# A change to a kernel

A Trainium2 kernel in Tile. Each change is traced through the code before it is run; then its result is given, and at the end why.

## The inputs

From the reference program:

~~~python
kernel_name = 'mk_conv_preact_d4_conv_nchw128_4a3cc7'
~~~

The reference program's inputs, by name, type and shape:

~~~text
x: float32 [8, 128, 64, 64]
L0_conv_conv_w: float32 [64, 64, 3, 3]
L0_conv_conv_b: float32 [64]
L0_conv_expand_w: float32 [64, 128]
L0_conv_concat_w: float32 [128, 64]
L0_conv_concat_b: float32 [64]
L0_conv_ln_g: float32 [64]
L0_conv_ln_b: float32 [64]
L0_conv_in_w: float32 [64, 256]
L0_conv_in_b: float32 [256]
L0_conv_conv1d_w: float32 [3, 128]
L0_conv_conv1d_b: float32 [128]
L0_conv_xproj_w: float32 [128, 36]
L0_conv_dt_w: float32 [4, 128]
L0_conv_dt_b: float32 [128]
L0_conv_A_log: float32 [128, 16]
L0_conv_D_ssm: float32 [128]
L0_conv_out_w: float32 [128, 64]
L0_conv_out_b: float32 [64]
L1_conv_w_down: float32 [128, 128, 9]
L1_conv_w_up: float32 [128, 128, 9]
L1_conv_w_right: float32 [128, 128, 9]
L1_conv_w_left: float32 [128, 128, 9]
L2_conv_w1: float32 [128, 128, 5, 1]
L2_conv_w3: float32 [128, 1, 3, 1]
L2_conv_w4: float32 [128, 3, 1, 8]
L3_conv_offset_w: float32 [27, 128, 3, 3]
L3_conv_offset_b: float32 [27]
L3_conv_dcn_w: float32 [128, 128, 3, 3]
L3_conv_dcn_b: float32 [128]
L3_conv_gamma: float32 [128]
L3_conv_beta: float32 [128]
~~~

## The kernel

This version passes the check below. Parts that the changes do not touch are left out, as marked.

~~~python
from contextlib import ExitStack
import numpy as np
import concourse.bass as bass
import concourse.tile as tile
from concourse import mybir
from concourse._compat import with_exitstack
from concourse.masks import make_identity
F32 = mybir.dt.float32
I32 = mybir.dt.int32
AF = mybir.ActivationFunctionType
ALU = mybir.AluOpType
PSUM = bass.MemoryType.PSUM
DRAM = bass.MemoryType.DRAM
P = 128
B, C, H, W = 8, 128, 64, 64
HW = H * W
NB2 = B // 2
GC, D, DI, N, R, KC = 64, 64, 128, 16, 4, 3
T = 512
TR = T // W
NCH = HW // T
READY = 16 * (NB2 * HW // (2 * T)) + 26
GOT = 6
KK = 9
SIDE = H + 3
DEEP = H + 4
NT = HW // P
@with_exitstack
def conv_preact_kernel(ctx: ExitStack, tc: tile.TileContext, a: dict, out: bass.AP):
# ... lines 30 to 32 left out
    const = ctx.enter_context(tc.tile_pool(name="const", bufs=1))
    dram = ctx.enter_context(tc.tile_pool(name="dram", bufs=1, space=DRAM))
    ident = const.tile([P, P], F32, name="ident")
    make_identity(nc, ident)
    gmat = const.tile([P, P], F32, name="gmat")
# ... lines 38 to 47 left out
    eps = const.tile([P, 1], F32, name="eps")
    nc.gpsimd.memset(eps, 1e-5)
    x1d = [dram.tile([C, HW], F32, name=f"x1d{b}") for b in range(B)]
    x2d = [dram.tile([C, HW], F32, name=f"x2d{b}") for b in range(B)]
    od = [dram.tile([C, HW], F32, name=f"od{b}") for b in range(B)]
    x3d = [dram.tile([C, HW], F32, name=f"x3d{b}") for b in range(B)]
    cd = [dram.tile([P, T], F32, name=f"cd{c}") for c in range(B * HW // (4 * T))]
    tables = [dram.tile([SIDE * DEEP, 2 * C], F32, name=f"table{b}") for b in range(B)]
    norm1 = const.tile([P, B, 2], F32, name="norm1")
    norm2 = {}
    with tc.tile_pool(name="x", bufs=1) as xp, tc.tile_pool(name="l1w", bufs=1) as wd, tc.tile_pool(
        name="l1ps", bufs=1, space=PSUM
    ) as pl:
        X = xp.tile([P, HW, NB2], F32, name="X")
# ... lines 62 to 73 left out
        st = const.tile([P, B * NCH, 6], F32, name="bn_st")
        with tc.tile_pool(name="l2w", bufs=1) as wp, tc.tile_pool(name="l2", bufs=2) as w2, tc.tile_pool(
            name="l3", bufs=2
        ) as w3, tc.tile_pool(name="l2ps", bufs=2, space=PSUM) as p2, tc.tile_pool(
            name="l3ps", bufs=3, space=PSUM
        ) as p3, tc.manual_schedule():
            st2 = [const.tile([P, NCH, 6], F32, name=f"st2_{b}") for b in range(B)]
            one = propagate(tc, a, wd, pl, X)
            next(one)
            for part in exchange(tc, w3, x1d, x2d, norm1, X, st2):
                if part >= 1:
                    next(one)
                    next(one)
            two = Layer2(tc, a, ident, gmat, eps, x2d, x3d, tables, norm2, wp, w2, p2)
            three = Layer3(tc, a, ident, tables, od, st, wp, w3, p3)
            def norm_of(b):
                n = group_norm(tc, w2, p2, gmat, eps, st2[b], "l2a")
                keep = const.tile([P, 2], F32, name=f"norm2_{b}")
                for i in range(2):
                    nc.vector.tensor_copy(keep[:, i : i + 1], n[i])
                norm2[b] = keep[:, 0:1], keep[:, 1:2]
            for b in range(NB2):
                norm_of(b)
            late = residual(tc, w3, x1d, x2d, X, st2, norm_of)
            plans = {}
            for b in range(B):
                for when, what in sorted(two.plan(b).items()):
                    n = b * two.TICKS + when
                    if b == NB2:
                        n = (b + 1) * two.TICKS - (two.TICKS - 5 - when) // 2
                    plans.setdefault(n, []).extend(what)
            last = NB2 * two.TICKS + 30
            for n in range(min(plans), (B + 1) * two.TICKS):
                b, i = n // two.TICKS - 1, n % two.TICKS
                if b >= 0:
                    three.tick(b, i, two.done[b], 2 if n < last else 0)
                for f in plans.pop(n, ()):
                    f()
# ... lines 112 to 114 left out
                elif n < last:
                    if n % 3:
                        next(one, None)
                else:
                    if n == last:
                        run(one)
                        three.bank = pl
                    if n < last + 12 or n % 3 == 0:
                        if next(late, True) and not three.more:
                            size = 3 * 4 * C
                            flat = X.rearrange("p h b -> p (h b)")
                            for i in range(HW * NB2 // size):
                                piece = flat[:, i * size : (i + 1) * size]
                                three.more.append(piece.rearrange("p (k q c) -> p k q c", k=3, c=C))
# ... lines 129 to 133 left out
def borders(tc, X, tables):
    nc = tc.nc
    zero = X[0:DEEP, HW - C // NB2 :, :].rearrange("p h b -> p (h b)")
    nc.vector.memset(zero, 0.0)
    for b in range(B):
# ... lines 139 to 148 left out
def layer0(tc, a, ident, gmat, x_in, x1d, cd, norm1, X, pl):
    nc = tc.nc
    CH = 2 * T
    CR = CH // W
    NCK = HW // CH
    with ExitStack() as ctx:
        wp = ctx.enter_context(tc.tile_pool(name="l0w", bufs=1))
        temps = ExitStack()
        tp = temps.enter_context(tc.tile_pool(name="l0t", bufs=1))
        pu = ctx.enter_context(tc.tile_pool(name="l0u", bufs=1, space=PSUM))
        py = ctx.enter_context(tc.tile_pool(name="l0y", bufs=1, space=PSUM))
        pg = ctx.enter_context(tc.tile_pool(name="l0g", bufs=2, space=PSUM))
        def load(name, shape, *parts, pool=wp):
            t = pool.tile(shape, F32, name=name)
            for sl, src in parts:
                nc.sync.dma_start(t[sl], src)
            return t
        early_x = X.rearrange("p h b -> p (h b)")[:, 0:HW]
        for i in range(4):
            part = slice(i * HW // 4, (i + 1) * HW // 4)
            nc.sync.dma_start(early_x[:, part], x_in[0][:, part])
        ALL, LO, HI = slice(0, P), slice(0, 64), slice(64, P)
        both = lambda src: ((LO, src), (HI, src))
# ... lines 172 to 191 left out
        a_neg = wp.tile([P, 8, 2], F32, name="a_neg")
# ... lines 193 to 196 left out
        with tc.manual_schedule():
            nc.vector.tensor_add(out_b, out_b, concat_b)
            eps = wp.tile([P, 1], F32, name="eps0")
            nc.gpsimd.memset(eps, 1e-5)
            def ps_g(name):
                return pg.tile([P, T], F32, tag="g", name=name)
            avg = wp.tile([P, P], F32, name="avg")
            xa = wp.tile([P, CR + 2, W], F32, name="xa")
# ... lines 205 to 209 left out
            ec = wp.tile([D, D], F32, name="ec")
            nc.vector.tensor_copy(ec, ps[LO, 0:D])
            row = wp.tile([D, 1], F32, name="row")
            nc.vector.reduce_sum(row, ec, axis=mybir.AxisListType.X)
            nc.vector.tensor_scalar_mul(row, row, -1.0 / D)
            ecc = wp.tile([D, D], F32, name="ecc")
# ... lines 216 to 218 left out
            cbc = wp.tile([P, 1], F32, name="cbc")
# ... lines 220 to 227 left out
            w_k = wp.tile([P, KC, DI], F32, name="w_k")
# ... lines 229 to 231 left out
            b_xc = wp.tile([DI, KC], F32, name="b_xc")
# ... lines 233 to 238 left out
            w_dt = wp.tile([DI, DI], F32, name="w_dt")
            nc.vector.tensor_copy(w_dt, ps[:, 0:DI])
            w_bc = wp.tile([DI, 4, 32], F32, name="w_bc")
# ... lines 242 to 247 left out
            n_of = tp.tile([P, 32], F32, name="n_of")
# ... lines 249 to 251 left out
            m_bc = wp.tile([P, 16, 8], F32, name="m_bc")
            nc.vector.tensor_copy(m_bc, n_of[:, 0:8].unsqueeze(1).to_broadcast([P, 16, 8]))
            m_bc = m_bc.rearrange("p d n -> p (d n)")
            m_y = wp.tile([P, 2, 32], F32, name="m_y")
# ... lines 256 to 265 left out
            w2 = ctx.enter_context(tc.tile_pool(name="l0", bufs=2))
            def norm_at(when, st, gm, rs, name):
                box = {}
                def gather():
                    mv = box["mv"] = w2.tile([P, 2], F32, name=f"mv_{name}")
                    nc.vector.bn_aggr(mv, st().rearrange("p a s -> p (a s)"))
                def mean():
                    mv = box["mv"]
                    ps = ps_g("ps_gn")
                    nc.tensor.matmul(ps[:, 0:1], lhsT=gmat, rhs=mv[:, 0:1], start=True, stop=True)
                    nc.vector.tensor_copy(gm, ps[:, 0:1])
                    dm = box["dm"] = w2.tile([P, 3], F32, name=f"{name}_dm")
                    nc.vector.tensor_sub(dm[:, 0:1], mv[:, 0:1], gm)
                    nc.vector.scalar_tensor_tensor(
                        dm[:, 1:2], dm[:, 0:1], dm[:, 0:1], mv[:, 1:2], ALU.mult, ALU.add
                    )
                def variance():
                    dm = box["dm"]
                    ps = ps_g("ps_gv")
                    nc.tensor.matmul(ps[:, 0:1], lhsT=gmat, rhs=dm[:, 1:2], start=True, stop=True)
                    nc.vector.tensor_copy(dm[:, 2:3], ps[:, 0:1])
                    variances.append((dm[:, 2:3], rs))
                for i, f in enumerate((gather, mean, variance)):
                    at(when + i, f)
            def negate():
                nc.scalar.activation(a_neg, a_neg, AF.Exp)
                nc.vector.tensor_scalar_mul(a_neg, a_neg, -1.0)
            total = B * NCK
            norm0 = {}
            S = {}
            events, first = {}, {}
            variances = []
            def logs(halves):
                for e, ln in halves:
                    nc.scalar.activation(ln, e, AF.Ln, bias=1.0)
                for v, _ in variances:
                    nc.scalar.activation(v, v, AF.Ln, bias=eps)
                nc.scalar.preload_act_table_set("exp_and_others")
                for v, rs in variances:
                    nc.scalar.activation(rs, v, AF.Exp, scale=-0.5)
                variances.clear()
            def at(when, what):
                events.setdefault(when, []).append(what)
            def ahead(when, what):
                first.setdefault(when, []).append(what)
            def plan_stats(b, t0, gap):
                st = w2.tile([P, 8, 6], F32, name="st0")
                n0 = norm0.setdefault(b, {})
                own = w2.tile([P, 4], F32, name="norm0", bufs=B)
                def part(i):
                    xs = w2.tile([P, T], F32, name="x_st", bufs=1)
                    nc.sync.dma_start(xs, x_in[b][:, i * T : (i + 1) * T])
                    at_next = lambda: nc.vector.bn_stats(st[:, i, :], xs)
                    return at_next
                n0["gm"], n0["rs"], n0["shift"] = (own[:, i : i + 1] for i in range(3))
                def shift():
                    nc.vector.scalar_tensor_tensor(n0["shift"], n0["gm"], -1.0, n0["rs"], ALU.mult, ALU.mult)
                def scale():
                    for name, w in (("ecc", ecc), ("ec", ec)):
                        own = n0[name] = w2.tile([D, 2, D], F32, name=f"{name}_b")
                        nc.vector.tensor_scalar_mul(own, w.unsqueeze(1).to_broadcast([D, 2, D]), n0["rs"][LO])
                def fold():
                    gm = n0["gm"]
                    for name, bias in (("ecc", cbc), ("ec", out_b)):
                        own = n0[name]
                        ps = ps_g("ps_fold")
                        nc.tensor.matmul(
                            ps[:, 0:1], lhsT=own.rearrange("p i d -> p (i d)"), rhs=gm[LO], start=True, stop=True
                        )
                        n0[name, "b"] = w2.tile([P, 1], F32, name=f"{name}_bias")
                        nc.vector.tensor_sub(n0[name, "b"], bias, ps[:, 0:1])
                def own_part(i):
                    nc.vector.bn_stats(st[:, i, :], early_x[:, i * T : (i + 1) * T])
                for i in range(8):
                    if b == 0:
                        at(t0 + gap * i, lambda i=i: own_part(i))
                        continue
                    box = {}
                    at(t0 + gap * i, lambda i=i, box=box: box.update(f=part(i)))
                    at(t0 + gap * i + gap - 1, lambda box=box: box["f"]())
                norm_at(t0 + 8 * gap, lambda: st, n0["gm"], n0["rs"], "n0")
                at(t0 + 8 * gap + 20, shift)
                at(64 * b - 42, scale)
                at(64 * b - 41, fold)
            def plan_chunk(c):
                b, g = c // NCK, c % NCK
                r0 = g * CR
                t0 = 16 * c
                s = S[c] = {}
                lo, hi = max(0, r0 - 1), min(H, r0 + CR + 1)
                first = lo - (r0 - 1)
                rows = slice(first, first + hi - lo)
                n0 = norm0.setdefault(b, {})
                def load_x():
                    nc.sync.dma_start(
                        xa[LO, 0:CR, :], x_in[b][LO, g * CH : (g + 1) * CH].rearrange("p (r w) -> p r w", w=W)
                    )
                def t_product():
                    n0 = norm0[b]
                    ps = ps_g("ps_t")
                    for h, sl in enumerate((LO, HI)):
                        nc.tensor.matmul(ps[sl, :], lhsT=n0["ecc"][:, 0, :], rhs=xa[LO, 8 * h : 8 * h + 8, :], start=True, stop=True)
                    q = s["q"] = w2.tile([P, KC - 1 + T], F32, name="q")
                    s["sq"] = w2.tile([P, T], F32, name="sq", bufs=1)
                    nc.scalar.activation(s["sq"], ps, AF.Square, bias=n0["ecc", "b"])
                    nc.scalar.activation(q[:, KC - 1 :], ps, AF.Identity, bias=n0["ecc", "b"])
                def t_var():
                    ps = ps_g("ps_var")
                    nc.tensor.matmul(ps, lhsT=avg, rhs=s["sq"], start=True, stop=True)
                    nc.scalar.copy(s["sq"], ps)
                    variances.append((s["sq"], s["sq"]))
                def t_norm():
                    q = s["q"]
                    if g == 0:
                        nc.gpsimd.memset(q[LO, 0 : KC - 1], 0.0)
                    nc.gpsimd.tensor_mul(q[:, KC - 1 :], q[:, KC - 1 :], s["sq"])
                def t_edge():
                    q = s["q"]
                    if g:
                        nc.scalar.copy(q[LO, 0 : KC - 1], S[c - 1]["q"][HI, T:])
                    nc.scalar.copy(q[HI, 0 : KC - 1], q[LO, T:])
                def xs_product():
                    q = s["q"]
                    s["xc"] = w2.tile([DI, 2, T], F32, name="xc", bufs=3)
                    ps = [ps_g("ps_x") for _ in range(2)]
                    for k in range(KC):
                        for h, sl in enumerate((LO, HI)):
                            nc.tensor.matmul(
                                ps[h], lhsT=w_k[sl, k, :], rhs=q[sl, k : k + T], start=(k == 0), stop=(k == KC - 1)
                            )
                    for h in range(2):
                        edge = KC - 1 if g == 0 and h == 0 else 0
                        x = s["xc"][:, h]
                        nc.scalar.activation(x[:, edge:], ps[h][:, edge:], AF.Silu, bias=b_xc[:, 2:3])
                        for i in range(edge):
                            nc.scalar.activation(x[:, i : i + 1], ps[h][:, i : i + 1], AF.Silu, bias=b_xc[:, i : i + 1])
                def z_product():
                    q = s["q"]
                    s["zs"] = w2.tile([DI, 2, T], F32, name="zs")
                    ps = [ps_g("ps_z") for _ in range(2)]
                    for h, sl in enumerate((LO, HI)):
                        nc.tensor.matmul(ps[h], lhsT=in_w[sl, DI:], rhs=q[sl, KC - 1 :], start=True, stop=True)
                    for h in range(2):
                        nc.scalar.activation(s["zs"][:, h], ps[h], AF.Silu, bias=in_b[:, 1:2])
                def v_product(h):
                    if h == 0:
                        for name in ("e", "rv", "w"):
                            s[name] = w2.tile([DI, 2, T], F32, name=name, bufs=1)
                    ps = ps_g("ps_v")
                    nc.tensor.matmul(ps, lhsT=w_dt, rhs=s["xc"][:, h], start=True, stop=True)
                    nc.scalar.activation(s["e"][:, h], ps, AF.Abs, bias=dt_b)
                    nc.scalar.activation(s["rv"][:, h], ps, AF.Relu, bias=dt_b)
                def v_exp():
                    e, w = s["e"], s["w"]
                    nc.scalar.activation(e, e, AF.Exp, scale=-1.0)
                    nc.scalar.activation(w, e, AF.Identity, bias=1.0)
                    nc.scalar.activation(w, w, AF.Identity, bias=1.0, scale=-1.0)
                def v_round():
                    nc.gpsimd.tensor_add(s["w"], s["e"], s["w"])
                def v_log():
                    logs([(s["e"], s["e"])])
                def v_sum(h, part):
                    w = s["w"][:, h]
                    if part == 0:
                        for name in ("dt", "u"):
                            s[name, h] = w2.tile([DI, T], F32, name=name)
                        nc.gpsimd.tensor_add(w, w, s["e"][:, h])
                        nc.gpsimd.tensor_add(s["dt", h], w, s["rv"][:, h])
                    else:
                        nc.gpsimd.tensor_mul(s["u", h], s["dt", h], s["xc"][:, h])
                def bc_product(h):
                    ps = ps_g("ps_bc")
                    nc.tensor.matmul(ps, lhsT=w_bc, rhs=s["xc"][:, h], start=True, stop=True)
                    s["bc", h] = w2.tile([P, T], F32, name="bc", bufs=1)
                    nc.scalar.copy(s["bc", h], ps)
                def spread(h, j, to):
                    rows = slice(32 * j, 32 * j + 32)
                    nc.tensor.matmul(to, lhsT=m_bc[rows], rhs=s["bc", h][rows], start=True, stop=True)
                def c_spread(h):
                    s["C", h] = w2.tile([P, 2, T], F32, name="C")
                    ps = [ps_g("ps_C") for _ in range(2)]
                    for k in range(2):
                        spread(h, k, ps[k])
                    for k in range(2):
                        nc.scalar.copy(s["C", h][:, k], ps[k])
                def b_spread(h):
                    s["B", h] = pu.tile([P, 2, T], F32, name="B_ps")
                    for k in range(2):
                        spread(h, 2 + k, s["B", h][:, k])
                def y_gate(h):
                    y = s["y", h] = s["xc"][:, h]
                    nc.vector.scalar_tensor_tensor(y, y, d_ssm, s["ps_y", h], ALU.mult, ALU.add)
                def y_mul(h):
                    y = s["y", h]
                    nc.gpsimd.tensor_mul(y, y, s["zs"][:, h])
                def load_again():
                    s["xr"] = w2.tile([P, CR + 2, W], F32, name="xr", bufs=1)
                    nc.sync.dma_start(s["xr"][:, rows, :], x_in[b].rearrange("p (r w) -> p r w", w=W)[:, lo:hi, :])
                def normalize():
                    n0 = norm0[b]
                    nc.scalar.activation(
                        xa[HI, rows, :], s["xr"][HI, rows, :], AF.Identity, bias=n0["shift"][HI], scale=n0["rs"][HI]
                    )
                taps = [4] + [k for k in range(9) if k != 4]
                def conv_taps(ks, r0=r0, own=s):
                    if 4 in ks:
                        own["ps_c"] = ps_g("ps_c") if own is s else pl.tile([P, T], F32, tag="ps_l1", name="ps_e")
                    for k in ks:
                        dy, dx = k // 3 - 1, k % 3 - 1
                        for h, sl in enumerate((HI, LO)):
                            q0 = r0 + 8 * h
                            o0, o1 = max(0, -(q0 + dy)), min(TR, H - q0 - dy)
                            c0, c1 = max(0, -dx), min(W, W - dx)
                            nc.tensor.matmul(
                                own["ps_c"].rearrange("p (r w) -> p r w", w=W)[sl, o0:o1, c0:c1],
                                lhsT=conv[HI, k, :],
                                rhs=xa[HI, 1 + 8 * h + o0 + dy : 1 + 8 * h + o1 + dy, c0 + dx : c1 + dx],
                                start=(k == 4), stop=(k == taps[-1]),
                            )
                    if taps[-1] in ks and own is s:
                        for h, sl in enumerate((HI, LO)):
                            nc.scalar.activation(
                                s["res"][HI, h], s["ps_c"][sl], AF.Relu, bias=conv_b[sl]
                            )
                def y_product():
                    n0 = norm0[b]
                    s["res"] = w2.tile([P, 2, T], F32, name="res", bufs=1)
                    ps = ps_g("ps_o")
                    x = s["xr"][LO, 1 : 1 + CR, :].rearrange("p (h r) w -> p h (r w)", h=2)
                    for h, sl in enumerate((LO, HI)):
                        nc.tensor.matmul(ps[sl], lhsT=n0["ec"][:, 0, :], rhs=x[:, h], start=True, stop=False)
                    for h, sl in enumerate((LO, HI)):
                        nc.tensor.matmul(ps[sl], lhsT=out_w, rhs=s["y", h], start=False, stop=True)
                    for h, sl in enumerate((LO, HI)):
                        nc.scalar.activation(s["res"][LO, h], ps[sl], AF.Relu, bias=n0["ec", "b"][sl])
                def out_add():
                    res = s["res"]
                    xr = s["xr"][:, 1 : 1 + CR, :].rearrange("p r w -> p (r w)")
                    res = res.rearrange("p h t -> p (h t)")
                    nc.gpsimd.tensor_add(res, res, xr)
                def keep_x():
                    nc.scalar.copy(X[:, g * CH : (g + 1) * CH, b], s["res"].rearrange("p h t -> p (h t)"))
                def norm_x(part):
                    if part == 0:
                        n0["shift1"] = w2.tile([P, 1], F32, name="shift1")
                        nc.vector.scalar_tensor_tensor(
                            n0["shift1"], norm1[:, b, 0:1], -1.0, norm1[:, b, 1:2], ALU.mult, ALU.mult
                        )
                    v = X[:, part * CH : (part + 1) * CH, b]
                    nc.scalar.activation(v, v, AF.Identity, bias=n0["shift1"], scale=norm1[:, b, 1:2])
                early = {}
                eb = b + NB2
                def early_load():
                    nc.sync.dma_start(
                        xa[HI, rows, :], x_in[eb].rearrange("p (r w) -> p r w", w=W)[HI, lo:hi, :]
                    )
                def early_norm():
                    v, n1 = xa[HI, rows, :], norm0[eb]
                    nc.scalar.activation(v, v, AF.Identity, bias=n1["shift"][HI], scale=n1["rs"][HI])
                def early_relu():
                    early["out"] = w2.tile([P, T], F32, tag="bc", name="early", bufs=1)
                    nc.scalar.activation(early["out"], early["ps_c"], AF.Relu, bias=conv_b)
                def early_store():
                    nc.sync.dma_start(cd[c], early["out"])
                def conv_load():
                    for h, sl in enumerate((HI, LO)):
                        nc.sync.dma_start(s["res"][HI, h], cd[c - total // 2][sl])
                def out_store():
                    nc.sync.dma_start(x1d[b][:, g * CH : (g + 1) * CH], s["res"].rearrange("p h t -> p (h t)"))
                def out_stats():
                    if g == 0:
                        s["st"] = w2.tile([P, 8, 6], F32, name="st1")
                    else:
                        s["st"] = S[c - 1]["st"]
                    for h in range(2):
                        nc.vector.bn_stats(s["st"][:, 2 * g + h, :], s["res"][:, h])
                def also(f, *args):
                    return lambda: f(*args)
                def exps():
                    nc.scalar.preload_act_table_set("exp_and_others")
                beside = c > total // 2
                s["z"] = z_product
                at(t0 - 40, load_x)
                at(t0 - 31 + beside, t_product)
                at(t0 - 30 + beside, t_var)
                if c == 0:
                    at(t0 - 45, also(logs, []))
                    at(t0 - 29, also(logs, []))
                at(t0 - 27, t_norm)
                at(t0 - 25, t_edge)
                if beside:
                    at(t0 - 22, S[c - 1]["z"])
                    ahead(t0 - 21, xs_product)
                    ahead(t0 - 21, exps)
                else:
                    at(t0 - 21, xs_product)
                    if c:
                        at(t0 - 21, S[c - 1]["z"])
                    at(t0 - 21, exps)
                if c == total - 1:
                    at(t0 - 5, z_product)
                    at(t0 - 5, exps)
                for h in range(2):
                    at(t0 - 18 + (2 if beside else 1) * h, also(v_product, h))
                    for part in range(2):
                        at(t0 - 10 + 6 * h + part, also(v_sum, h, part))
                    at(t0 - 3 - beside + 8 * h, also(bc_product, h))
                    at(t0 - 1 + 8 * h, also(c_spread, h))
                    (ahead if beside else at)(t0 + (0 if beside else -1) + 8 * h, also(b_spread, h))
                    at(t0 + 11 + 8 * h, also(y_gate, h))
                at(t0 + 14, also(y_mul, 0))
                at(t0 + 20, also(y_mul, 1))
                at(t0 - 16, v_exp)
                at(t0 - 14, v_round)
                at(t0 - 12, v_log)
                at(t0 + 14, load_again)
                at(t0 + 22, y_product)
                if b < NB2:
                    at(t0 + 20, normalize)
                    for j in range(3):
                        at(t0 + 24 + j, also(conv_taps, taps[3 * j : 3 * j + 3]))
                    at(t0 + 27, early_load)
                    at(t0 + 30, early_norm)
                    for j, ks in enumerate((taps[0:3], taps[3:5], taps[5:7], taps[7:9])):
                        at(t0 + 31 + j, also(conv_taps, ks, r0, early))
                    at(t0 + 34, early_relu)
                    at(t0 + 35, early_store)
                else:
                    at(t0 + 22, conv_load)
                at(t0 + 27, out_add)
                at(t0 + 29, out_store)
                at(t0 + 29, out_stats)
                if b < NB2:
                    at(t0 + 30, keep_x)
                if g == NCK - 1:
                    norm_at(t0 + 32, lambda: s["st"], norm1[:, b, 0:1], norm1[:, b, 1:2], "n1")
                    if b < NB2:
                        for part in range(4):
                            at(t0 + 38 + part, also(norm_x, part))
            def where(i):
                return i // 16, i // 8 % 2, i % 8
            steps = {}
            def step_spread(i, name):
                c, h, q = where(i)
                d0 = where_d(q)
                to = w2.tile([P, T], F32, name=f"{name}_s", bufs=3)
                steps.setdefault(i, {})[name] = to
                nc.sync.dma_start(to, S[c][name, h][d0 : d0 + 16].unsqueeze(1).to_broadcast([16, 8, T]))
            def step_decay(i):
                c, h, q = where(i)
                da = steps[i]["da"] = w2.tile([P, 2, T], F32, name="da", bufs=3)
                for k in range(2):
                    nc.scalar.activation(da[:, k], steps[i]["dt"], AF.Exp, scale=a_neg[:, q, k : k + 1])
            def step_scan(i):
                c, h, q = where(i)
                s, st = S[c], steps[i]
                if q == 0:
                    s["carry", h] = w2.tile([P, 8, 2], F32, name="carry")
                ub = pu.tile([P, 2, T], F32, name="ub_ps")
                nc.vector.tensor_mul(ub, st["u"].unsqueeze(1).to_broadcast([P, 2, T]), s["B", h])
                hb = st["hb"] = w2.tile([P, 2, T], F32, name="hb", bufs=7)
                for k in (0, 1):
                    if h:
                        start = s["carry", 0][:, q, k : k + 1]
                    elif c % NCK:
                        start = S[c - 1]["carry", 1][:, q, k : k + 1]
                    else:
                        start = 0.0
                    nc.vector.tensor_tensor_scan(hb[:, k, :], st["da"][:, k, :], ub[:, k, :], start, ALU.mult, ALU.add)
            def step_weigh(i):
                c, h, q = where(i)
                hb = steps[i]["hb"]
                nc.gpsimd.tensor_copy(S[c]["carry", h][:, q, :], hb[:, :, T - 1])
                nc.gpsimd.tensor_mul(hb, hb, S[c]["C", h])
            def round_sum(i):
                c, h, q = where(i)
                if q == 0:
                    S[c]["ps_y", h] = py.tile([DI, T], F32, name="ps_y")
                for k in range(2):
                    for j in range(4):
                        nc.tensor.matmul(
                            S[c]["ps_y", h][32 * j : 32 * j + 32, :],
                            lhsT=m_y[:, q // 4, :],
                            rhs=steps[i + j]["hb"][:, k, :],
                            start=(q == 0 and k == 0), stop=(q == 4 and k == 1),
                        )
            n_steps = 16 * total
            for c in range(total):
                plan_chunk(c)
                if c % NCK == 0:
                    b = c // NCK
                    if b == 0:
                        plan_stats(b, -72, 1)
                        at(-42, negate)
                    else:
                        plan_stats(b, 64 * b - 92 if b < NB2 else 64 * (b - NB2) - 26, 4)
            for i in range(min(events), n_steps + 60):
                for what in first.pop(i, ()):
                    what()
                if 0 <= i - 1 < n_steps:
                    step_weigh(i - 1)
                if 0 <= i + 2 < n_steps:
                    step_decay(i + 2)
                if 0 <= i < n_steps:
                    step_scan(i)
                if 0 <= i + 3 < n_steps:
                    step_spread(i + 3, "u")
                if 0 <= i + 5 < n_steps:
                    step_spread(i + 5, "dt")
                if i % 4 == 1 and 0 <= i - 5 < n_steps:
                    round_sum(i - 5)
                for what in events.pop(i, ()):
                    what()
                yield i
            logs([])
def run(thread):
    for _ in thread:
        pass
def exchange(tc, pool, x1d, x2d, norm1, X, st2):
    nc = tc.nc
    shift = pool.tile([P, NB2], F32, name="shift", bufs=1)
    for i in range(NB2):
        gm, rs = norm1[:, NB2 + i, 0:1], norm1[:, NB2 + i, 1:2]
        nc.vector.scalar_tensor_tensor(shift[:, i : i + 1], gm, -1.0, rs, ALU.mult, ALU.mult)
    def load(queue, b0, g):
        pair = pool.tile([P, 3, T], F32, tag="got", name="pair", bufs=GOT)
        for i in range(2):
            queue.dma_start(pair[:, i], x1d[b0 + i][:, g * T : (g + 1) * T])
        return pair
    ahead = [load(nc.sync, b0, 0) for b0 in (0, 2)]
    for g in range(NCH):
        s = slice(g * T, (g + 1) * T)
        new = [load(nc.scalar, b0, g) for b0 in (4, 6)]
        old, ahead = ahead, []
        for b in range(NB2):
            x = old[b // 2][:, b % 2]
            (nc.vector if b % 2 else nc.gpsimd).tensor_add(x, x, X[:, s, b])
        if g + 1 < NCH:
            ahead = [load(nc.sync, b0, g + 1) for b0 in (0, 2)]
        for b in range(NB2):
            x = old[b // 2][:, b % 2]
            nc.sync.dma_start(x2d[b][:, s], x)
            nc.vector.bn_stats(st2[b][:, g, :], x)
        for i in range(NB2):
            rs = norm1[:, NB2 + i, 1:2]
            nc.scalar.activation(X[:, s, i], new[i // 2][:, i % 2], AF.Identity, bias=shift[:, i : i + 1], scale=rs)
        yield g
def residual(tc, pool, x1d, x2d, X, st2, norm_of):
    nc = tc.nc
    tiles = {}
    def load(n):
        b, g = NB2 + n // NCH, n % NCH
        tiles[n] = pool.tile([P, T], F32, name="res")
        nc.sync.dma_start(tiles[n], x1d[b][:, g * T : (g + 1) * T])
    def add(n):
        b, g = NB2 + n // NCH, n % NCH
        s = slice(g * T, (g + 1) * T)
        nc.vector.tensor_add(tiles[n], tiles[n], X[:, s, b - NB2])
        nc.vector.bn_stats(st2[b][:, g, :], tiles[n])
    def store(n):
        b, g = NB2 + n // NCH, n % NCH
        nc.sync.dma_start(x2d[b][:, g * T : (g + 1) * T], tiles[n])
        if g == NCH - 1:
            norm_of(b)
    total = NB2 * NCH
    for n in range(total + 2):
        if 0 <= n - 2 < total:
            store(n - 2)
        if n < total:
            load(n)
        if 0 <= n - 1 < total:
            add(n - 1)
        yield
def propagate(tc, a, wp, psum, X):
    nc = tc.nc
    K, PAD = 9, 4
    names = ("w_down", "w_up", "w_right", "w_left")
    for i, name in enumerate(names):
        w = wp.tile([P, K, P], F32, name="w_dir")
        nc.sync.dma_start(w, a[name])
        yield
        v = X.rearrange("p (h w) b -> p h w b" if i < 2 else "p (h w) b -> p w h b", w=W)
        reverse = i % 2
        for s in range(1, H):
            cur = H - 1 - s if reverse else s
            prev = cur + 1 if reverse else cur - 1
            ps = psum.tile([P, W, NB2], F32, tag="ps_l1", name="ps_l1")
            for k in [PAD] + [k for k in range(K) if k != PAD]:
# ... lines 754 to 763 left out
def group_norm(tc, pool, psum, gmat, eps, st, tag):
    nc = tc.nc
    mv = pool.tile([P, 2], F32, name="gn_mv")
    nc.vector.bn_aggr(mv, st.rearrange("p a s -> p (a s)"))
    ps = psum.tile([P, T], F32, tag=tag, name="gn_ps")
    nc.tensor.matmul(ps[:, 0:1], lhsT=gmat, rhs=mv[:, 0:1], start=True, stop=True)
    n = pool.tile([P, 4], F32, name="gn", bufs=4)
    gm, rs, shift, dm = (n[:, i : i + 1] for i in range(4))
    nc.vector.tensor_copy(gm, ps[:, 0:1])
    nc.vector.tensor_sub(dm, mv[:, 0:1], gm)
# ... lines 774 to 776 left out
    nc.vector.reciprocal(rs, rs)
    nc.vector.scalar_tensor_tensor(shift, gm, -1.0, rs, ALU.mult, ALU.mult)
    return rs, shift
class Layer2:
    TICKS = 96
    def __init__(self, tc, a, ident, gmat, eps, x2d, x3d, tables, norm2, wp, w2, pp):
# ... lines 783 to 786 left out
        self.w1 = wp.tile([P, 5, P], F32, name="w1")
        nc.sync.dma_start(self.w1, a["w1"])
        self.w3 = wp.tile([P, 3], F32, name="w3")
        nc.sync.dma_start(self.w3, a["w3"])
        w4s = wp.tile([P, 3, 8], F32, name="w4s")
        nc.sync.dma_start(w4s, a["w4"])
        self.w4 = wp.tile([P, 3, P], F32, name="w4")
# ... lines 794 to 798 left out
        self.offw = wp.tile([P, KK, 32], F32, name="offw")
        nc.vector.memset(self.offw, 0.0)
        nc.sync.dma_start(self.offw[:, :, 0 : 3 * KK], a["offset_w"])
        self.offb = wp.tile([P, 1], F32, name="offb")
# ... lines 803 to 805 left out
        base_i = w2.tile([P, NT, 3, 3, 2], I32, tag="fi", name="base_i", bufs=1)
# ... lines 807 to 816 left out
        self.base = wp.tile([P, NT, 2 * KK], F32, name="base")
        nc.vector.tensor_copy(self.base, base_i.rearrange("p t i j c -> p t (i j c)"))
        self.x3h = wp.tile([P, H // 2 + 2, W], F32, name="x3h")
        nc.vector.memset(self.x3h, 0.0)
        edge = wp.tile([P, 1], F32, name="edge")
        nc.vector.tensor_add(edge, ident[:, W - 1 : W], ident[:, P - 1 : P])
        self.inside = wp.tile([P, 1], F32, name="inside")
        nc.vector.tensor_scalar(self.inside, edge, -1.0, 1.0, ALU.mult, ALU.add)
        self.done = {}
    def plan(self, b):
        nc, w2, pp = self.nc, self.w2, self.pp
        events = {}
        def at(when, f, *args):
            events.setdefault(when, []).append(lambda: f(*args))
        rows = lambda ap: ap.rearrange("p (r w) -> p r w", w=W)
        x2_rows, x3_rows = rows(self.x2d[b]), rows(self.x3d[b])
        S = {}
        def x2_load(g):
            lo, hi = max(0, g * TR - 1), min(H, g * TR + TR + 3)
            S["x2", g] = w2.tile([P, TR + 4, W], F32, name="x2")
            at_ = lo - (g * TR - 1)
            nc.sync.dma_start(S["x2", g][:, at_ : at_ + hi - lo, :], x2_rows[:, lo:hi, :])
            S["in", g] = lo, hi, at_
        def x2_norm(g):
            rs, shift = self.norm2[b]
            lo, hi, at_ = S["in", g]
            S["xn", g] = w2.tile([P, TR + 4, W], F32, name="xn2", bufs=1)
            sl = slice(at_, at_ + hi - lo)
            nc.scalar.activation(S["xn", g][:, sl, :], S["x2", g][:, sl, :], AF.Identity, bias=shift, scale=rs)
        def t1_product(g):
            r0 = g * TR
            first, last = (r0 + 1 if g else 0), min(H, r0 + TR + 1)
            t1 = S["t1", g] = w2.tile([P, TR + 2, W], F32, name="t1")
            if g == 0:
                nc.vector.memset(t1[:, 0, :], 0.0)
            else:
                nc.scalar.copy(t1[:, 0:2, :], S["t1", g - 1][:, TR : TR + 2, :])
            if last < r0 + TR + 1:
                nc.vector.memset(t1[:, TR + 1, :], 0.0)
            for a0, a1 in ([(0, 1)] if g == 0 else []) + [(r0 + 1, last)]:
                ps = pp.tile([P, TR, W], F32, tag="l2a", name="ps_t1")
# ... lines 858 to 870 left out
        def t4_product(g):
            ps = S["t4", g] = pp.tile([P, TR, W], F32, tag="l2b", name="ps_t4", bufs=1)
            for k in (1, 0, 2):
                dx = 2 * (k - 1)
                c0, c1 = max(0, -dx), min(W, W - dx)
                nc.tensor.matmul(
                    ps[:, :, c0:c1],
                    lhsT=self.w4[:, k, :],
                    rhs=S["xn", g][:, 1 : 1 + TR, c0 + dx : c1 + dx],
                    start=(k == 1),
                    stop=(k == 2),
                )
        def t3_start(g):
            acc = S["acc", g] = pp.tile([P, TR, W], F32, tag="l2a", name="ps_t3")
            nc.scalar.activation(acc, S["t1", g][:, 0:TR, :], AF.Identity, scale=self.w3[:, 0:1])
        def t3_gate(g):
            acc, t1, t4 = S["acc", g], S["t1", g], S["t4", g]
            nc.vector.scalar_tensor_tensor(acc, t1[:, 1 : 1 + TR, :], self.w3[:, 1:2], acc, ALU.mult, ALU.add)
            t3 = w2.tile([P, TR, W], F32, name="t3")
            nc.vector.scalar_tensor_tensor(t3, t1[:, 2 : 2 + TR, :], self.w3[:, 2:3], acc, ALU.mult, ALU.add)
            nc.vector.tensor_mul(t4, t3, t4)
            nc.vector.tensor_add(t3, S["x2", g][:, 1 : 1 + TR, :], t4)
            S["x3", g] = t3.rearrange("p r w -> p (r w)")
            nc.sync.dma_start(self.x3d[b][:, g * T : (g + 1) * T], S["x3", g])
        def x3_stats(g):
            if g == 0:
                S["st"] = w2.tile([P, NCH, 6], F32, name="st3")
            nc.vector.bn_stats(S["st"][:, g, :], S["x3", g])
        def x3_norm_stats():
            S["n3"] = group_norm(self.tc, w2, pp, self.gmat, self.eps, S["st"], "l2a")
        HR = H // 2
        def x3_load(u):
            r0 = u * HR
            lo, hi = max(0, r0 - 1), min(H, r0 + HR + 1)
            S["x3h"] = self.x3h
            S["at"] = slice(lo - (r0 - 1), hi - (r0 - 1))
            nc.sync.dma_start(S["x3h"][:, S["at"], :], x3_rows[:, lo:hi, :])
        def x3_norm():
            rs, shift = S["n3"]
            v = S["x3h"][:, S["at"], :]
            nc.scalar.activation(v, v, AF.Identity, bias=shift, scale=rs)
        def tokens(u, g, slot):
            tab = self.tables[b].rearrange("(x y) (s c) -> x y s c", y=DEEP, c=C)
            x3 = S["x3h"].rearrange("p r w -> p (r w)")
            ps = pp.tile([P, 4, P], F32, tag="l2a", name="ps_tok")
# ... lines 916 to 918 left out
            if slot == 0:
                S["tok"] = w2.tile([P, 4, 2, C], F32, name="tok")
# ... lines 921 to 932 left out
        def offsets(ks, u):
            if 4 in ks:
                S["off"] = pp.tile([P, TR, W], F32, tag="l2b", name="ps_off", bufs=1)
# ... lines 936 to 949 left out
        def offsets_out(u):
            omc = w2.tile([P, T], F32, name="omc", bufs=1)
            nc.scalar.activation(omc, S["off"].rearrange("p r w -> p (r w)"), AF.Identity, bias=self.offb)
            ps = pp.tile([P, 4, 4, 32], F32, tag="l2a", name="ps_om")
# ... lines 954 to 957 left out
            if u == 0:
                S["om"] = w2.tile([P, NT, 3 * KK], F32, name="om", bufs=1)
# ... lines 960 to 962 left out
        def yx(ap):
            v = ap.rearrange("p t (k c) -> p t k c", c=2)
            return v[:, :, :, 0], v[:, :, :, 1]
        def tile18(name):
            return w2.tile([P, NT, 2 * KK], F32, name=name, bufs=1)
        def positions():
            pos = S["pos"] = S["om"][:, :, 0 : 2 * KK]
            nc.vector.tensor_add(pos, pos, self.base)
            nc.vector.tensor_scalar(pos, pos, -2.0, float(H), ALU.max, ALU.min)
            S["mask"] = S["om"][:, :, 2 * KK :]
            nc.scalar.activation(S["mask"], S["mask"], AF.Sigmoid)
        def floors():
            fi = w2.tile([P, NT, 2 * KK], I32, name="fi", bufs=1)
            nc.vector.tensor_copy(fi, S["pos"])
            fl = S["fl"] = tile18("fl")
            nc.vector.tensor_copy(fl, fi)
            up = S["up"] = tile18("up")
            nc.vector.tensor_tensor(up, fl, S["pos"], ALU.is_gt)
            nc.vector.tensor_sub(fl, fl, up)
        def fractions():
            nc.vector.tensor_sub(S["pos"], S["pos"], S["fl"])
            nc.vector.tensor_scalar(S["up"], S["pos"], -1.0, 1.0, ALU.mult, ALU.add)
            S["wgt"] = w2.tile([P, NT, KK, 4], F32, name="wgt")
            S["idx"] = w2.tile([P, NT, KK], I32, name="idx")
            fy, fx = yx(S["fl"])
            lin = S["lin"] = w2.tile([P, NT, KK], F32, name="lin", bufs=1)
            nc.vector.scalar_tensor_tensor(lin, fx, float(DEEP), fy, ALU.mult, ALU.add)
            nc.vector.tensor_scalar_add(S["idx"], lin, float(2 * DEEP + 2))
        def weights(dy):
            lo, hi = S["up"], S["pos"]
            nc.vector.tensor_mul(S["lin"], S["mask"], yx((lo, hi)[dy])[0])
            for dx, w in enumerate((lo, hi)):
                nc.vector.tensor_mul(S["wgt"][:, :, :, 2 * dy + dx], S["lin"], yx(w)[1])
            if dy:
                self.done[b] = S["idx"], S["wgt"]
# ... lines 998 to 1025 left out
class Layer3:
    PAIR, G3, WT = 2, 3, 16
    def __init__(self, tc, a, ident, tables, od, st, wp, w2, pp):
        nc = self.nc = tc.nc
        self.ident, self.tables, self.od, self.st = ident, tables, od, st
        self.w2, self.pp = w2, pp
        self.dcn_w = wp.tile([P, KK, P], F32, name="dcn_w")
        nc.sync.dma_start(self.dcn_w, a["dcn_w"])
        self.dcn_b = wp.tile([P, 1], F32, name="dcn_b")
        nc.sync.dma_start(self.dcn_b, a["dcn_b"])
        self.bank = self.wps = None
        self.more, self.turns = [], 0
        self.late = {}
        self.n = 0
    def later(self, ticks, f, *args):
        self.late.setdefault(self.n + ticks, []).append(lambda: f(*args))
    def fetch(self, b, t, k0, idx):
# ... lines 1043 to 1045 left out
        if at_ < GOT:
            got = self.w2.tile([P, G3, 4, C], F32, name="got", bufs=GOT)
        else:
            got = self.more[at_ - GOT]
        for k in range(G3):
# ... lines 1051 to 1057 left out
    def weigh(self, b, t, k0, wgt, got, sums):
        nc, G3 = self.nc, self.G3
        if k0 == 0 and t % self.WT == 0:
            self.wps = None
            if self.bank is not None:
                self.wps = self.bank.tile([P, self.WT, KK, 3], F32, tag="ps_l1", name="wps")
                nc.scalar.copy(self.wps, wgt[:, t : t + self.WT, :, 0:3])
        if k0 == 0 and t % self.PAIR == 0:
            self.samp = self.w2.tile([P, KK, self.PAIR * P], F32, name="samp")
        w = wgt[:, t, k0 : k0 + G3, 0:3] if self.wps is None else self.wps[:, t % self.WT, k0 : k0 + G3, :]
        nc.vector.tensor_mul(
            got[:, :, 0:3, :], got[:, :, 0:3, :], w.unsqueeze(3).to_broadcast([P, G3, 3, C])
# ... lines 1070 to 1075 left out
        self.later(2, self.turn, got, sums, self.samp, k0, t % self.PAIR * P)
        if k0 + G3 == KK and t % self.PAIR == self.PAIR - 1:
            self.later(4, self.convolve, b, t + 1 - self.PAIR, self.samp)
    def sum(self, got, sums):
        for n in range(sums):
            q = 2 - n
            self.nc.vector.tensor_add(got[:, :, 0:q, :], got[:, :, 0:q, :], got[:, :, q : 2 * q, :])
    def turn(self, got, sums, samp, k0, col):
        nc, parts = self.nc, 4 >> sums
        ps = self.pp.tile([P, self.G3, P], F32, name="ps_s")
        for k in range(self.G3):
            for q in range(parts):
                nc.tensor.matmul(
                    ps[:, k, :], lhsT=got[:, k, q, :], rhs=self.ident, is_transpose=True,
                    start=(q == 0), stop=(q == parts - 1),
                )
        self.later(1, self.keep, ps, samp, k0, col)
    def keep(self, ps, samp, k0, col):
        self.nc.scalar.copy(samp[:, k0 : k0 + self.G3, col : col + P], ps)
    def convolve(self, b, t0, samp):
        nc, N2 = self.nc, self.PAIR * P
        ps = self.pp.tile([P, N2], F32, name="ps_o", bufs=1)
        for k in range(KK):
            nc.tensor.matmul(
                ps, lhsT=self.dcn_w[:, k, :], rhs=samp[:, k, :], start=(k == 0), stop=(k == KK - 1)
            )
        self.later(1, self.bias, b, t0, ps)
    def bias(self, b, t0, ps):
        N2 = self.PAIR * P
        if t0 % 4 == 0:
            self.out = self.w2.tile([P, T], F32, name="o_out")
        o = self.out[:, t0 % 4 * P : t0 % 4 * P + N2]
        self.nc.scalar.activation(o, ps, AF.Identity, bias=self.dcn_b)
        if t0 % 4:
            self.later(1, self.store, b, t0 // 4, self.out)
    def store(self, b, g, out):
        self.nc.sync.dma_start(self.od[b][:, g * T : (g + 1) * T], out)
        self.nc.vector.bn_stats(self.st[:, b * NCH + g, :], out)
    def tick(self, b=None, i=0, data=None, sums=1):
        if b is not None:
            t, k0 = i // 3, i % 3 * self.G3
            got = self.fetch(b, t, k0, data[0])
        for f in self.late.pop(self.n, ()):
            f()
        if b is not None:
            self.weigh(b, t, k0, data[1], got, sums)
        self.n += 1
def finish(tc, a, eps, od, x3d, y_out, st, wp):
    nc = tc.nc
    E = 2 * T
    gamma = wp.tile([P, 1], F32, name="gamma")
    nc.sync.dma_start(gamma, a["gamma"])
    beta = wp.tile([P, 1], F32, name="beta")
    nc.sync.dma_start(beta, a["beta"])
    mv = wp.tile([P, 2], F32, name="bn_mv")
    nc.vector.bn_aggr(mv, st.rearrange("p a s -> p (a s)"))
    sc = wp.tile([P, 1], F32, name="bn_sc")
# ... lines 1133 to 1135 left out
    with tc.tile_pool(name="l3e", bufs=4) as ep:
        for b in range(B):
            for g in range(HW // E):
                s = slice(g * E, (g + 1) * E)
                x3 = ep.tile([P, E], F32, name="x3")
                nc.sync.dma_start(x3, x3d[b][:, s])
                v = ep.tile([P, E], F32, name="o_in")
# ... lines 1143 to 1186 left out
def kernel(**inputs):
# ... lines 1188 to 1191 left out
    for name, v in layouts({k: np.asarray(v) for k, v in inputs.items()}).items():
        v = np.ascontiguousarray(v)
        arrays[f"in_{name}"] = v
        args[name] = nc.dram_tensor(f"in_{name}", v.shape, mybir.dt.from_np(v.dtype), kind="ExternalInput").ap()
    out = nc.dram_tensor("out", (B, C, H, W), F32, kind="ExternalOutput").ap()
# ... lines 1197 to 1200 left out
~~~

## The check

Each version is built for the chip and then run in the instruction-level simulator with its race detector on. The run must end, and the outputs must be finite and agree with the reference within bounds. A version can fail by a data race, a semaphore race, a deadlock, NaN or inf, wrong values, a read of memory that it has not written, or a refusal by the build. The simulator fills memory that was never written with NaN and refuses most reads of bytes that still belong to an earlier tile. Tile gives a tile its slot at its first write; tiles of one tag take their slots in the order in which the code first writes them, while other ready work may be reordered; a deadlock over slots is found when the kernel is built. The race detector takes semaphore waits and drains, with what follows from them, as order. Queue order serves between TensorE's matmuls and transposes, except in the row-tile case below; on another engine it does not order a compute instruction's write after an earlier compute instruction's read, whatever the distance. It also counts as data races, when nothing orders them, two engines on one PSUM bank and 32-partition quadrant, reads included; two matmuls from different row tiles of one tiling mode into one bank and quadrant; and two Pool instructions in which different Q7 cores both read or both write the same 16 partitions, the cores being counted from each operand's start partition. A wait on an engine's compute instruction covers its earlier compute instructions. Most reads of SBUF or PSUM bytes last written under another tensor's name are refused, padding included.

## Change 1, to the kernel above

~~~diff
--- before.py
+++ after.py
@@ -550,6 +550,7 @@
                 at(t0 - 30 + beside, t_var)
                 if c == 0:
                     at(t0 - 45, also(logs, []))
+                if c <= 1:
                     at(t0 - 29, also(logs, []))
                 at(t0 - 27, t_norm)
                 at(t0 - 25, t_edge)
@@ -568,16 +569,17 @@
                 for h in range(2):
                     at(t0 - 18 + (2 if beside else 1) * h, also(v_product, h))
                     for part in range(2):
-                        at(t0 - 10 + 6 * h + part, also(v_sum, h, part))
-                    at(t0 - 3 - beside + 8 * h, also(bc_product, h))
-                    at(t0 - 1 + 8 * h, also(c_spread, h))
-                    (ahead if beside else at)(t0 + (0 if beside else -1) + 8 * h, also(b_spread, h))
+                        at(t0 - (14 if c == h == 0 else 10) + 6 * h + part, also(v_sum, h, part))
+                    lead = 12 if c == h == 0 else 0
+                    at(t0 - 3 - beside + 8 * h - lead, also(bc_product, h))
+                    at(t0 - 1 + 8 * h - lead, also(c_spread, h))
+                    (ahead if beside else at)(t0 + (0 if beside else -1) + 8 * h - lead, also(b_spread, h))
                     at(t0 + 11 + 8 * h, also(y_gate, h))
                 at(t0 + 14, also(y_mul, 0))
                 at(t0 + 20, also(y_mul, 1))
                 at(t0 - 16, v_exp)
-                at(t0 - 14, v_round)
-                at(t0 - 12, v_log)
+                at(t0 - (14 if c else 16), v_round)
+                at(t0 - (12 if c else 15), v_log)
                 at(t0 + 14, load_again)
                 at(t0 + 22, y_product)
                 if b < NB2:
@@ -658,7 +660,9 @@
                         plan_stats(b, -72, 1)
                         at(-42, negate)
                     else:
-                        plan_stats(b, 64 * b - 92 if b < NB2 else 64 * (b - NB2) - 26, 4)
+                        near = b % NB2 < 2 and b != NB2 + 1
+                        start = 64 * b - 92 if b < NB2 else 64 * (b - NB2) - 26
+                        plan_stats(b, (-8 if b < NB2 else -7) if near else start, 3 if near else 4)
             for i in range(min(events), n_steps + 60):
                 for what in first.pop(i, ()):
                     what()
~~~

### Trace

1. The diff, hunk by hunk.
 - Hunk 1: `logs([])` at `t0 - 29` now also runs for c = 1, at tick -13. It touches the `variances` list and the `sq` tile.
 - Hunk 2: for c = 0, h = 0, `v_sum` moves from -10/-9 to -14/-13. `bc_product` moves from -3 to -15, `c_spread` from -1 to -13 and `b_spread` from -1 to -13. For c = 0, `v_round` moves to -16 and `v_log` to -15. Tags written: `w`, `e`, `dt`, `u`, `bc`, `C`, `B_ps`, `g`.
 - Hunk 3: `plan_stats` for b = 1 starts at -8 (was -28) and for b = 4 at -7 (was -26), both with gap 3 instead of 4. Since `b != NB2 + 1`, b = 5 keeps 38 and gap 4.

2. Hunk 1 with the moved `v_log`. `t_var` of c = 1 runs at 16 - 30 = -14 and appends `(s["sq"], s["sq"])`. `v_log` of c = 0 used to run at -12 and consume that entry; it now runs at -15, before the append. Does `t_norm` of c = 1 at -11 then multiply by a raw variance? No: the added `logs([])` at -13 turns `sq` into its inverse root first.

3. Order inside chunk 0.
 - `v_product` runs at -18 and -17, creating `e`, `rv`, `w`.
 - At -16 `v_exp` is registered before `v_round`, so `w` is written by ScalarE before `nc.gpsimd.tensor_add(s["w"], s["e"], s["w"])`.
 - At -15 `v_log` writes `e`, and at -14 `v_sum(0, 0)` adds it. `v_sum(0, 1)` at -13 reads `dt` and `xc`; `xc` comes from `xs_product` at -21.
 - For h = 1, `v_sum` stays at -4 and -3, before `v_product` of c = 1 at -2 takes the single slots of `e` and `rv` and `v_exp` of c = 1 at 0 that of `w`.
 Each read follows its write.

4. `bc`, one slot. h = 0 is written at -15 and read by `c_spread` and `b_spread` at -13; h = 1 is written at 5. The first use of that slot by `early_relu` is at 34. `B_ps`, one slot, is written at -13, read by `step_scan` 0 to 7, and next written at 7 after `step_scan(7)`. `c_spread` holds two `g` tiles at once with two slots, and no `ps_c` is open before tick 24. The `C` tile is first needed by `step_weigh(0)` at tick 1.

5. `x_st`, `bufs=1`, shared by b = 1 and b = 4.
 - b = 1 loads at -8, -5, -2, ..., 13, with statistics at -6, -3, ..., 15.
 - b = 4 loads at -7, -4, ..., 14, with statistics at -5, -2, ..., 16.
 The load at -7 needs the slot whose last reader comes at -6. Can that wait close a cycle through the sync queue? A DMA queued behind the load would have to feed a VectorE instruction ahead of that `bn_stats`.
 Take T = 2: b = 4 loads in the events of tick 2, and b = 1's `bn_stats` is at tick 3. `step_scan(3)` stands ahead of it and needs u(3), issued in tick 0, and dt(3), issued in tick -2. Both are ahead of the load.
 The spread DMAs of tick 3 are u(6) and dt(8), first used at ticks 6 and 5. The load of b = 1 at tick -5 precedes the statistics of b = 4 in the same tick, with only events between. No cycle is formed.

6. Statistics of b = 1. `norm_at` is at -8 + 24 = 16, so gather is at 16, mean at 17 and variance at 18. `v_log` of c = 2 at 32 - 12 = 20 writes `rs`. `scale` at 64 - 42 = 22 and `fold` at 23 follow. `shift` is at 16 + 20 = 36, and its first reader is `normalize` of c = 4 at 64 + 20 = 84. This one is in time.

7. Statistics of b = 4. `norm_at` is at -7 + 24 = 17: gather 17, mean 18 (writes `gm`), variance 19, `rs` at 20. `scale` at 214 and `fold` at 215 are far away. Who reads `shift` and `rs` early? `early_norm` of chunks 0 to 3, since `eb = b + NB2` = 4 for b = 0. It reads `bias=n1["shift"][HI], scale=n1["rs"][HI]` at `at(t0 + 30, early_norm)`.
 For c = 0 that is tick 30. `at(t0 + 8 * gap + 20, shift)` gives -7 + 24 + 20 = 37. In the earlier version it was -26 + 32 + 20 = 26, four ticks ahead of the read.

8. Does anything else write that column before tick 30? `own` is a `[P, 4]` tile of tag `norm0` with `bufs=B`, one slot per image. `gm` is column 0 (`mean`, 18), `rs` column 1 (`logs`, 20), and `shift` column 2. Only `shift()` writes column 2, at 37. `n0["shift"]` is a slice taken at planning time, so no key error stops it: the activation is issued at tick 30 over column 2, HI partitions.
 Could dependency tracking put the later writer first? An instruction traced later is a write after a read, so Tile makes the VectorE write wait for the ScalarE read, the wrong way round for the value. The tile already has its slot, from `gm` at 18, so the access goes to bytes not yet written under the name `norm0`.

9. What the bytes hold: either never-written fill, or what an earlier tile left if the pool lies over a closed one; the closing of `temps` is in left-out lines. Either way it is an unwritten read. If it ran on, NaN fill would pass through the bias into `xa` and the early convolution of image 4.

10. Remaining readers: `early_norm` of c = 1 is at 46, after 37. For b = 5, `shift` stays at 38 + 32 + 20 = 90, before c = 4's `early_norm` at 94. Images 6 and 7 keep their starts.

11. Weighing. Hunks 1 and 2 and the `x_st` interleave close. Hunk 3 leaves one certain fault on every schedule: `early_norm` of chunk 0 at tick 30 takes a bias column first written at tick 37. The forecast is a read of memory not yet written, with NaN on the way as the alternative label of the same fault.

Verdict before the run: it reads memory that it has not written, or goes out of bounds (chance of passing: 4 in 100).

### Result

The version read memory that it had not written, or went out of bounds.

~~~text
RuntimeError: Attempt to read data for sbuf tensor norm0_285 (id: 54) accessed memory that's potentially conflicting with
  - xproj_w_164 (line 162, id: 14)
~~~

## Trying a fix

Step 7 found it; step 9 allowed for an older tile's bytes. `norm0_285` (id 54) is the tile whose `shift` column is read at tick 30 before its write at 37; `xproj_w_164` (line 162, id 14) names the bytes' earlier owner. The shift must come between ticks 20 and 30.

~~~diff
--- before.py
+++ after.py
@@ -345,5 +345,5 @@
                     at(t0 + gap * i + gap - 1, lambda box=box: box["f"]())
                 norm_at(t0 + 8 * gap, lambda: st, n0["gm"], n0["rs"], "n0")
-                at(t0 + 8 * gap + 20, shift)
+                at(t0 + 8 * gap + (9 if gap == 3 else 20), shift)
                 at(64 * b - 42, scale)
                 at(64 * b - 41, fold)
~~~

With gap 3, `shift` runs at tick 26 for image 4 and 25 for image 1, after `logs` writes `rs` at 20 and before the reads at 30 and 84. Image 0 keeps 20, since its `rs` comes only at -45. No tile is added. The build already accepted the `x_st` interleave; the remaining risk is a fault that the stopped run had not reached. Chance of passing: 88 in 100.

The patched version passed the check.

The message names a `norm0` tile but neither its image nor its column; those come from the code, and the pass of a patch that moves only `shift` bears them out in the simulator. The patched version was not run on a chip. The patch cures the fault: it moves one instruction for each of images 1 and 4 and adds no waits beyond the dependencies. Image 4's `shift` returns to tick 26, where it stood before the change. No part of the change is given up. The new 9 relies on `logs` at tick 20, and no run tested hunks 1 and 2 alone.

## Why change 1 failed

The write of a value planned by tick must be issued before its earliest reader is, since tracking makes a reader wait only for writes that the code has already issued. Before the change the early start of image 4's statistics protected the fixed delay of 20; the delay line itself never looked at the reader. A chip would meet the fault too, though the version was not run on one: by the code the activation adds a bias not yet computed, so the first early convolution of image 4 is wrong.

The trace in hindsight. The forecast was right. Steps 7 and 8 decided it.

Step 5 is false in "u(6) and dt(8), first used at ticks 6 and 5": `step_decay(i + 2)` reads dt(8) at tick 6, so both are first used at tick 6. Its finding of no cycle is unaffected.

Step 9 left open what the bytes held, as that rested on left-out lines. The message settles it for the second choice, an earlier tile's bytes. The trace named no second fault, and the patched version showed none.

To carry over. When a change moves or compresses a planned producer chain, recompute the tick of every step that hangs on it by a fixed delay, and compare it with the earliest reader, including readers planned under another index such as `eb = b + NB2`.
